# A change to a kernel

A Trainium2 kernel in Tile for eight cores. Each change is traced through the code before it is run; then its result is given, and at the end why.

## The inputs

From the reference program:

~~~python
kernel_name = 'mk_adaln_ffn_d1_seqx_r8_b09360'
~~~

The reference program's inputs, by name, type and shape, before any split over the cores:

~~~text
x: bfloat16 [4, 256, 256]
cond_1024: bfloat16 [4, 128]
L0_cond_W3: bfloat16 [128, 256]
L0_cond_b3: bfloat16 [256]
L0_cond_W2: bfloat16 [256, 256]
L0_cond_b2: bfloat16 [256]
L0_ffn_ln_w: bfloat16 [256]
L0_ffn_ff_ln_w: bfloat16 [256]
L0_ffn_wq: bfloat16 [256, 2048]
L0_ffn_wk: bfloat16 [256, 512]
L0_ffn_wv: bfloat16 [256, 512]
L0_ffn_wo: bfloat16 [2048, 256]
L0_ffn_wg: bfloat16 [256, 16]
L0_ffn_w1: bfloat16 [16, 256, 256]
L0_ffn_w3: bfloat16 [16, 256, 256]
L0_ffn_w2: bfloat16 [16, 256, 256]
~~~

## The kernel

This version passes the check below.

~~~python
from contextlib import ExitStack
import ml_dtypes
import numpy as np
import concourse.bass as bass
import concourse.tile as tile
from concourse import mybir
F32 = mybir.dt.float32
BF = mybir.dt.bfloat16
ACT = mybir.ActivationFunctionType
ALU = mybir.AluOpType
AX = mybir.AxisListType
NEG = -1.0e30
PAD = -3.0e38
EPS = 1e-05
def input_shard_spec():
    ab = ("core_a", "core_b")
    return {"x": (ab, None, None), "cond_1024": (ab, None)}
def _tokens(par):
    own, oth = np.arange(128) * 2 + par, np.arange(128) * 2 + 1 - par
    return own, np.concatenate([oth[0:64], own[0:64], oth[64:128], own[64:128]])
def _mask(par):
    own, tok = _tokens(par)
    return np.where(tok[None, 0:128] <= own[0:64, None], 0.0, NEG).astype(np.float32)
def _const_core():
    half = 32
    inv = (1.0 / 150000.0 ** (np.arange(half, dtype=np.float32) / np.float32(half))).astype(np.float32)
    ang = np.arange(256, dtype=np.float32)[:, None] * inv[None, :]
    cos, sin = np.cos(ang).astype(np.float32), np.sin(ang).astype(np.float32)
    tab = np.concatenate([cos, cos, -sin, sin], 1)
    res = []
    for par in range(2):
        own, tok = _tokens(par)
        res.append(np.concatenate([tab[tok[0:128]], tab[tok[128:256]], tab[own] / 8.0, np.tile(_mask(par), (2, 1))], 1))
    return np.concatenate(res, 0).astype(ml_dtypes.bfloat16)
def _const_pick():
    res = np.zeros((4, 32, 2, 128), np.float32)
    for c in range(2):
        res[:, c, c] = 1.0
    return res.reshape(128, 256).astype(ml_dtypes.bfloat16)
def kernel(tc: tile.TileContext, ins: dict, outs: list) -> None:
    nc = tc.nc
    out = outs[0]
    x = ins["x"]
    cc_dram = nc.inline_tensor(_const_core(), name="cc_tab")
    pk_dram = nc.inline_tensor(_const_pick(), name="pk_tab")
    with ExitStack() as es:
        cp = es.enter_context(tc.sbuf_pool(name="cp", bufs=1))
        wp = es.enter_context(tc.sbuf_pool(name="wp", bufs=2))
        ps = es.enter_context(tc.psum_pool(name="ps", bufs=1))
        turn = [0]
        def bank(tag, shape, dt=F32, n=None):
            if n is None:
                n = turn[0]
                turn[0] += 1
            else:
                n += base
            return ps.tile(shape, dt, name="t_" + tag, tag=f"bank{n % 8}", bufs=1)
        def row(key):
            return ins[key][:].rearrange("(o n) -> o n", o=1)
        rows = cp.tile([1, 5, 256], BF, name="rows")
        w3c = cp.tile([128, 256], BF, name="w3c")
        x_sb = cp.tile([128, 2, 256], BF, name="x_sb")
        w2c = cp.tile([128, 2, 256], BF, name="w2c")
        condT = cp.tile([128, 1], BF, name="condT")
        nc.sync.dma_start(x_sb[:], x[0, :, :].rearrange("(t p) n -> p t n", p=128))
        nc.sync.dma_start(condT[:], ins["cond_1024"][:, :].rearrange("o p -> p o"))
        nc.sync.dma_start(w3c[:], ins["L0_cond_W3"][:, :])
        nc.sync.dma_start(w2c[:], ins["L0_cond_W2"][:, :].rearrange("(k p) n -> p k n", p=128))
        cols = cp.tile([128, 2, 2, 1], BF, name="cols")
        def load_col(j, key):
            nc.sync.dma_start(cols[:, j], ins[key][:].rearrange("(k p o) -> p k o", p=128, o=1))
        load_col(0, "L0_cond_b2")
        wk = cp.tile([128, 2, 512], BF, name="wk")
        nc.sync.dma_start(wk[:], ins["L0_ffn_wk"][:, :].rearrange("(k p) n -> p k n", p=128))
        load_col(1, "L0_ffn_ln_w")
        wq = [cp.tile([128, 2, 512], BF, name=f"wq{b}") for b in range(4)]
        wqv = ins["L0_ffn_wq"][:, :].rearrange("(k p) (b n) -> b p k n", p=128, b=4)
        for b in range(2):
            nc.sync.dma_start(wq[b][:], wqv[b])
        nc.sync.dma_start(rows[:, 2, :], row("L0_cond_b2"))
        wv = cp.tile([128, 2, 512], BF, name="wv")
        nc.sync.dma_start(wv[:], ins["L0_ffn_wv"][:, :].rearrange("(k p) n -> p k n", p=128))
        for b in range(2, 4):
            nc.sync.dma_start(wq[b][:], wqv[b])
        nc.sync.dma_start(rows[:, 4, :], row("L0_ffn_ff_ln_w"))
        wg = cp.tile([128, 2, 16], BF, name="wg")
        nc.sync.dma_start(wg[:], ins["L0_ffn_wg"][:, :].rearrange("(k p) n -> p k n", p=128))
        wo = cp.tile([128, 16, 256], BF, name="wo")
        nc.sync.dma_start(wo[:], ins["L0_ffn_wo"][:, :].rearrange("(k p) n -> p k n", p=128))
        wm = {}
        for q in range(4):
            for key in ("w1", "w3", "w2"):
                wm[key, q] = cp.tile([128, 4, 2, 256], BF, name=f"{key}_{q}")
                for k in range(2):
                    nc.sync.dma_start(
                        wm[key, q][:, :, k, :],
                        ins["L0_ffn_" + key][4 * q : 4 * q + 4, 128 * k : 128 * k + 128, :].rearrange("e p n -> p e n"),
                    )
        es.enter_context(tc.manual_schedule(engines={mybir.EngineType.PE, mybir.EngineType.Activation, mybir.EngineType.DVE, mybir.EngineType.Pool}))
        ones = cp.tile([128, 128], BF, name="ones")
        nc.vector.memset(ones[:], 1.0)
        nc.scalar.preload_act_table_set("natural_log_exp_and_others")
        epsc = cp.tile([128, 1], F32, name="epsc")
        nc.vector.memset(epsc[:], EPS)
        frac = cp.tile([128, 1], BF, name="frac")
        nc.vector.memset(frac[:], 1.0 / 256.0)
        apar = nc.scalar.partition_id() % 2
        ident = cp.tile([128, 128], BF, name="ident")
        nc.gpsimd.dma_start(rows[:, 1, :], row("L0_cond_b3"))
        nc.gpsimd.memset(ident[:], 0.0)
        nc.gpsimd.affine_select(ident[:], ident[:], pattern=[[-1, 128]], compare_op=ALU.not_equal, fill=1.0, base=0, channel_multiplier=1)
        gpar = nc.gpsimd.partition_id() % 2
        cc = cp.tile([128, 512], BF, name="cc")
        nc.gpsimd.dma_start(cc[:], cc_dram[bass.ds(gpar * 128, 128), :])
        picks = cp.tile([128, 2, 128], BF, name="picks")
        nc.gpsimd.dma_start(picks[:].rearrange("p h k -> p (h k)"), pk_dram[:, :])
        shift = cp.tile([128, 128], BF, name="shift")
        nc.gpsimd.memset(shift[:], 0.0)
        nc.gpsimd.affine_select(shift[:], shift[:], pattern=[[-1, 128]], compare_op=ALU.not_equal, fill=1.0, base=-64, channel_multiplier=1)
        nident = cp.tile([128, 128], BF, name="nident")
        nc.gpsimd.memset(nident[:], 0.0)
        nc.gpsimd.affine_select(nident[:], nident[:], pattern=[[-1, 128]], compare_op=ALU.not_equal, fill=-1.0, base=0, channel_multiplier=1)
        x_own = cp.tile([128, 256], BF, name="x_own")
        nc.gpsimd.dma_start(x_own[:, None, :], x[0, :, :].rearrange("(p two) n -> p two n", two=2)[:, bass.ds(gpar, 1), :])
        rhs = [cp.tile([128, 192], BF, name=f"rhs{j}") for j in range(2)]
        mx = [cp.tile([128, 2, 2, 32], BF, name=f"mx{j}") for j in range(2)]
        for j in range(2):
            nc.vector.memset(mx[j][:], 0.0)
        v_sb = cp.tile([128, 2, 8, 64], BF, name="v_sb")
        lg = cp.tile([128, 32], F32, name="lg")
        nc.vector.memset(lg[:], PAD)
        t8 = cp.tile([128, 8], F32, name="t8")
        nc.vector.memset(t8[:], PAD)
        one1 = ones[0:1, 0:1]
        near = cc[:, 384:512]
        def keep_warm(n, w=4, b=None):
            pw = bank("b", [128, w, 128], n=b)
            for _ in range(n):
                nc.tensor.matmul(pw[:], lhsT=ones[:], rhs=ones[:, None, :].broadcast_to([128, w, 128]), start=True, stop=True)
        keep_warm(4)
        keep_warm(1, 2)
        pxt = bank("a", [128, 2, 256], BF)
        for t in range(2):
            for k in range(2):
                nc.tensor.transpose(pxt[:, k, 128 * t : 128 * t + 128], x_sb[:, t, 128 * k : 128 * k + 128], ident[:])
        xT = cp.tile([128, 2, 256], BF, name="xT")
        pxv = pxt[:].rearrange("p k (q two) -> p k two q", two=2)
        nc.scalar.copy(xT[:, :, None, 64:192], pxv[:, :, bass.ds(apar, 1), :])
        nc.scalar.copy(
            xT[:].rearrange("p k (r i) -> p k r i", r=4)[:, :, 0:4:3, :],
            pxv[:, :, bass.ds(apar * (-1) + 1, 1), :].rearrange("p k two (r i) -> p k (two r) i", r=2),
        )
        pvs = bank("a", [128, 2])
        for k in range(2):
            for t in range(2):
                nc.tensor.matmul(pvs[:, k : k + 1], lhsT=x_sb[:, t, 128 * k : 128 * k + 128], rhs=frac[:], start=(t == 0), stop=(t == 1))
        keep_warm(1, 1)
        pq = bank("o", [128, 2])
        for k in range(2):
            nc.tensor.matmul(pq[:, k : k + 1], lhsT=w3c[:, 128 * k : 128 * k + 128], rhs=condT[:], start=True, stop=False)
            nc.tensor.matmul(pq[:, k : k + 1], lhsT=rows[:, 1, 128 * k : 128 * k + 128], rhs=one1, start=False, stop=True)
        qe = cp.tile([128, 2], F32, name="qe")
        nc.vector.tensor_scalar(qe[:], pq[:], 0.0, 256.0, ALU.max, ALU.mult)
        keep_warm(5, 1)
        w2s = cp.tile([128, 2, 256], BF, name="w2s")
        s2 = cp.tile([128, 2], BF, name="s2")
        nc.vector.tensor_tensor(s2[:], pvs[:], qe[:], ALU.mult)
        for k in range(2):
            nc.vector.tensor_scalar(w2s[:, k, :], w2c[:, k, :], qe[:, k : k + 1], None, ALU.mult)
        cT = cp.tile([128, 2, 256], BF, name="cT")
        hT = cp.tile([128, 2, 256], BF, name="hT")
        sq = cp.tile([128, 2, 256], BF, name="sq")
        pct = [bank("a", [128, 256]) for _ in range(2)]
        def c_mm(m):
            for k in range(2):
                nc.tensor.matmul(pct[m][:], lhsT=w2s[:, k, 128 * m : 128 * m + 128], rhs=xT[:, k, :], start=(k == 0), stop=(k == 1))
        pbs = bank("o", [128, 2])
        for m in range(2):
            for k in range(2):
                nc.tensor.matmul(pbs[:, m : m + 1], lhsT=w2c[:, k, 128 * m : 128 * m + 128], rhs=s2[:, k : k + 1], start=(k == 0), stop=(k == 1))
        bcol = cp.tile([128, 2], F32, name="bcol")
        nc.vector.tensor_tensor(bcol[:], pbs[:], cols[:, 0, :, 0], ALU.add)
        lncol = cp.tile([128, 2], F32, name="lncol")
        nc.vector.tensor_copy(lncol[:], cols[:, 1, :, 0])
        keep_warm(1, 1)
        c_mm(0)
        c_mm(1)
        pco = bank("a", [128, 256])
        for k in range(2):
            nc.tensor.matmul(pco[:], lhsT=xT[:, k, 64:192], rhs=w2s[:, k, :], start=(k == 0), stop=False)
            nc.tensor.matmul(pco[:], lhsT=s2[:, k : k + 1].broadcast_to([128, 128]), rhs=w2c[:, k, :], start=False, stop=False)
        nc.scalar.activation(cT[:, 0, :], pct[0][:], ACT.Relu, bias=bcol[:, 0:1])
        nc.vector.tensor_scalar(cT[:, 1, :], pct[1][:], bcol[:, 1:2], 0.0, ALU.add, ALU.max)
        nc.scalar.activation(hT[:, 0, :], cT[:, 0, :], ACT.Copy, scale=lncol[:, 0:1])
        nc.vector.tensor_scalar(hT[:, 1, :], cT[:, 1, :], lncol[:, 1:2], None, ALU.mult)
        nc.scalar.activation(sq[:, 0, :], cT[:, 0, :], ACT.Square)
        nc.vector.tensor_tensor(sq[:, 1, :], cT[:, 1, :], cT[:, 1, :], ALU.mult)
        hTo = hT[:, :, 64:192]
        q_sb = [cp.tile([128, 4, 128], BF, name=f"q_sb{b}") for b in range(4)]
        qf = [cp.tile([128, 8, 64], BF, name=f"qf{b}") for b in range(4)]
        qr = [cp.tile([128, 8, 64], BF, name=f"qr{b}") for b in range(4)]
        def key_tile(t):
            return [(slice(0, 128), slice(0, 128))] if t == 0 else [(slice(0, 64), slice(192, 256)), (slice(64, 128), slice(128, 192))]
        def keyed(w, t):
            pt = bank("b", [128, 8, 64])
            for k in range(2):
                for rows_o, cols in key_tile(t):
                    nc.tensor.matmul(pt[rows_o], lhsT=hT[:, k, cols], rhs=w[:, k, :], start=(k == 0), stop=(k == 1))
            return pt
        pk = [keyed(wk, 0)]
        pss = bank("o", [128, 3])
        for t in range(3):
            for rows_o, cols in key_tile(t) if t < 2 else [(slice(0, 128), slice(64, 192))]:
                for k in range(2):
                    nc.tensor.matmul(pss[rows_o, t : t + 1], lhsT=sq[:, k, cols], rhs=ones[:, 0:1], start=(k == 0), stop=(k == 1))
        kb = cp.tile([128, 2, 8, 64], BF, name="kb")
        nc.vector.tensor_copy(kb[:, 0], pk[0][:])
        lms = cp.tile([128, 3], F32, name="lms")
        nc.scalar.activation(lms[:], pss[:], ACT.Ln, bias=epsc[:], scale=1.0 / 256.0)
        rinv = cp.tile([128, 3], F32, name="rinv")
        nc.scalar.activation(rinv[:], lms[:], ACT.Exp, scale=-0.5)
        def proj_mms(b):
            pqh = bank("a", [128, 8, 64])
            for k in range(2):
                nc.tensor.matmul(pqh[:], lhsT=hTo[:, k, :], rhs=wq[b][:, k, :], start=(k == 0), stop=(k == 1))
            return pqh
        def proj_out(b, pqh):
            nc.scalar.copy(qf[b][:], pqh[:])
        def proj(b):
            proj_out(b, proj_mms(b))
        proj(0)
        pk.append(keyed(wk, 1))
        nc.tensor.matmul(pco[:], lhsT=ones[0:1, 0:128], rhs=rows[:, 2, :], start=False, stop=True)
        nc.scalar.copy(kb[:, 1], pk[1][:])
        tab = cp.tile([128, 3, 2, 64], BF, name="tab")
        for t in (2, 0, 1):
            nc.vector.tensor_scalar(tab[:, t].rearrange("p c d -> p (c d)"), cc[:, 128 * t : 128 * t + 128], rinv[:, t : t + 1], None, ALU.mult)
        kk = cp.tile([128, 2, 8, 64], BF, name="kk")
        kT = [cp.tile([128, 2, 256], BF, name=f"kT{b}") for b in range(4)]
        def rope_k(g0, n, parts=(0, 1), e2=nc.vector):
            gs = slice(g0, g0 + n)
            if 1 not in parts:
                kcu[g0] = [wp.tile([128, 2, n, 64], BF, name=f"{nm}_{g0}", bufs=1) for nm in ("kc", "ku")]
            elif 0 in parts:
                kcu[g0] = [wp.tile([128, 2, n, 64], BF, name=nm) for nm in ("kc", "ku")]
            kc, ku = kcu[g0]
            if 0 in parts:
                nc.vector.tensor_tensor(kc[:], kb[:, :, gs, :], tab[:, 0:2, None, 0, :].broadcast_to([128, 2, n, 64]), ALU.mult)
                for ts in (slice(0, 1), slice(1, 2)) if e2 is nc.gpsimd else (slice(0, 2),):
                    for lo, hi in ((0, 32), (32, 0)):
                        sin = tab[:, ts, None, 1, lo : lo + 32].broadcast_to([128, ts.stop - ts.start, n, 32])
                        e2.tensor_tensor(ku[:, ts, :, lo : lo + 32], kb[:, ts, gs, hi : hi + 32], sin, ALU.mult)
            if 1 in parts:
                nc.vector.tensor_tensor(kk[:, :, gs, :], kc[:], ku[:], ALU.add)
        kcu = {}
        def trans_k(b, copy=nc.scalar.copy, n=None):
            pkt = bank("o", [128, 2, 256], BF, n)
            for j in range(2):
                for t in range(2):
                    for i in range(2):
                        nc.tensor.transpose(pkt[64 * i : 64 * i + 64, j, 128 * t : 128 * t + 128], kk[:, t, 2 * b + j, :], ident[:])
            copy(kT[b][:], pkt[:])
        pT = {}
        oT = [cp.tile([128, 4, 128], BF, name=f"oT{b}") for b in range(4)]
        def rope_q(b, fast, parts=(0, 1, 2), qc=None, qu=None):
            e = nc.vector if fast else nc.gpsimd
            if 0 in parts:
                qc = wp.tile([128, 8, 64], BF, name="qc")
                e.tensor_tensor(qc[:], qf[b][:], tab[:, 2, None, 0, :].broadcast_to([128, 8, 64]), ALU.mult)
            if 1 in parts:
                qu = wp.tile([128, 8, 64], BF, name="qu")
                e.tensor_tensor(qu[:, :, 0:32], qf[b][:, :, 32:64], tab[:, 2, None, 1, 0:32].broadcast_to([128, 8, 32]), ALU.mult)
                e.tensor_tensor(qu[:, :, 32:64], qf[b][:, :, 0:32], tab[:, 2, None, 1, 32:64].broadcast_to([128, 8, 32]), ALU.mult)
            if 2 in parts:
                e.tensor_tensor(qr[b][:], qc[:], qu[:], ALU.add)
            return qu if parts == (1,) else qc
        def trans_q_mms(b, n=None):
            pqt = bank("o", [128, 4, 128], BF, n)
            for c in range(4):
                nc.tensor.transpose(pqt[:, c, :], qr[b][:, 2 * c : 2 * c + 2, :], ident[:])
            return pqt
        def trans_q(b, n=None):
            nc.scalar.copy(q_sb[b][:], trans_q_mms(b, n)[:])
        def halves(i):
            return slice(64 * i, 64 * i + 64)
        def scores_near(b, n0=None, n1=None):
            p1 = [bank("a", [128, 4, 128], n=n) for n in (n0, n1)]
            for i, pick in ((0, ident), (1, shift)):
                nc.tensor.matmul(p1[i][:], lhsT=pick[halves(i), :], rhs=near[halves(i), None, :].broadcast_to([64, 4, 128]), start=True, stop=False)
            for c in range(4):
                for i in range(2):
                    nc.tensor.matmul(p1[i][:, c, :], lhsT=q_sb[b][halves(i), c, :], rhs=kT[b][halves(i), c // 2, 0:128], start=False, stop=(c == 3))
            m = mx[b % 2]
            for i in range(2):
                nc.vector.tensor_reduce(m[:, :, i, 0:2], p1[i][:].rearrange("p (g c) k -> p g c k", c=2), axis=AX.X, op=ALU.max)
        def scores_far(b, n=None):
            m = mx[b % 2]
            m1 = wp.tile([128, 4], BF, name="m1")
            m1s = wp.tile([128, 4], BF, name="m1s")
            p1b = bank("a", [128, 4, 128], n=n)
            if True:
                nc.tensor.matmul(p1b[:], lhsT=ident[:], rhs=near[:, None, :].broadcast_to([128, 4, 128]), start=True, stop=False)
            for c in range(4):
                for i in range(2):
                    nc.tensor.matmul(p1b[halves(i), c, :], lhsT=q_sb[b][halves(i), c, 64:128], rhs=kT[b][halves(i), c // 2, 128:256], start=False, stop=(c == 3))
            far = p1b
            nc.vector.tensor_reduce(m1[:], far[:], axis=AX.X, op=ALU.max)
            nc.vector.tensor_copy(m1s[64:128, :], m1[0:64, :])
            for i, far_max in ((1, m1), (0, m1s)):
                nc.vector.tensor_tensor(m[64:128, :, i, 0:2], m[64:128, :, i, 0:2], far_max[64:128, :].rearrange("p (g c) -> p g c", c=2), ALU.max)
        def trans_max(b, n):
            pm = bank("o", [128, 192], n=n)
            flat = mx[b % 2][:].rearrange("p g i c -> p (g i c)")
            nc.tensor.matmul(pm[:, 0:128], lhsT=flat, rhs=nident[:], start=True, stop=True)
            nc.tensor.matmul(pm[:, 128:192], lhsT=flat, rhs=nident[:, 64:128], start=True, stop=True)
            nc.vector.tensor_copy(rhs[b % 2][:], pm[:])
        p2s = {}
        def exps_main(b, g):
            if g == 0:
                p2s[b] = [[bank("b", [128, 2, 192], n=2 * gg + i) for i in range(2)] for gg in range(2)]
            p2 = p2s[b][g]
            cs = slice(2 * g, 2 * g + 2)
            for i in range(2):
                nc.tensor.matmul(p2[i][:, :, 0:128], lhsT=kT[b][halves(i), g, 0:128], rhs=q_sb[b][halves(i), cs, :], start=True, stop=False)
            for i in range(2):
                nc.tensor.matmul(p2[i][:, :, 128:192], lhsT=kT[b][halves(i), g, 128:256], rhs=q_sb[b][halves(i), cs, 64:128], start=False, stop=False)
            for i in range(2):
                nc.tensor.matmul(
                    p2[i][:].rearrange("p c (r q) -> p c r q", q=64)[:, :, 0:3:2, :],
                    lhsT=near[halves(i), :],
                    rhs=ident[halves(i), None, None, halves(i)].broadcast_to([64, 2, 2, 64]),
                    start=False,
                    stop=False,
                )
        def exps(b):
            pT[b] = wp.tile([128, 2, 2, 2, 192], BF, name="pT")
            for c in range(2):
                for j in range(4):
                    rows_j = slice(32 * j, 32 * j + 32)
                    nc.tensor.matmul(p2s[b][j // 2][j % 2][:, c, :], lhsT=picks[rows_j, c, :], rhs=rhs[b % 2][rows_j, :], start=False, stop=(c == 1), tile_position=(32 * j, 0))
            for g in range(2):
                for i in range(2):
                    nc.scalar.activation(pT[b][:, g, i], p2s[b][g][i][:], ACT.Exp)
        def values(b, n0, n1, g0=0, n=2):
            pr = bank("o", [128, 2 * n, 128], n=n0)
            po = bank("o", [128, 2 * n, 128], n=n1)
            for g in range(g0, g0 + n):
                cs = slice(2 * (g - g0), 2 * (g - g0) + 2)
                for dst, lhs in ((pr, lambda far: ones[:, 0:64]), (po, lambda far: v_sb[:, far, 2 * b + g, :])):
                    for far in range(2):
                        ks = slice(128 * far, 128 + 64 * far)
                        for i in range(2):
                            nc.tensor.matmul(dst[halves(i), cs, 64 * far : 128], lhsT=lhs(far), rhs=pT[b][:, g, i, :, ks], start=(g == g0 and far == 0), stop=(g == g0 + n - 1 and far == 1))
            return oT[b][:, 2 * g0 : 2 * g0 + 2 * n, :], po, pr
        def inverted(*sums):
            logs = []
            for dst, po, pr in sums:
                logs.append(wp.tile(list(pr.shape), F32, name="ln_s"))
                nc.scalar.activation(logs[-1][:], pr[:], ACT.Ln)
            out_s = []
            for (dst, po, pr), ln_s in zip(sums, logs):
                rb = wp.tile(list(pr.shape), BF, name="rb")
                nc.scalar.activation(rb[:], ln_s[:], ACT.Exp, scale=-1.0)
                out_s.append((dst, po, rb))
            return out_s
        def scaled(dst, po, rb):
            nc.vector.tensor_tensor(dst, po[:], rb[:], ALU.mult)
        def cols(k):
            return slice(128 * k, 128 * k + 128)
        def wo_sum(b, cs):
            for c in cs:
                for k in range(2):
                    nc.tensor.matmul(px2[k][:], lhsT=oT[b][:, c, :], rhs=wo[:, 4 * b + c, cols(k)], start=False, stop=(b == 3 and c == 3))
        def load_v_mms(t):
            return keyed(wv, t)
        def load_v_out(t, pv):
            nc.scalar.activation(v_sb[:, t], pv[:], ACT.Copy, scale=rinv[:, t : t + 1])
        qc0 = rope_q(0, True, (0,))
        qu0 = rope_q(0, True, (1,))
        rope_k(0, 2, (0,), nc.gpsimd)
        rope_q(0, True, (2,), qc0, qu0)
        rope_k(0, 2, (1,), nc.gpsimd)
        proj(1)
        rope_q(1, False)
        c_own = cp.tile([128, 256], F32, name="c_own")
        nc.scalar.activation(c_own[:], pco[:], ACT.Relu)
        load_v_mm = [load_v_mms(0)]
        pj2 = proj_mms(2)
        trans_q(0)
        rope_k(2, 2, (0,))
        trans_k(0, nc.vector.tensor_copy)
        rope_k(2, 2, (1,))
        load_v_out(0, load_v_mm[0])
        proj_out(2, pj2)
        rope_q(2, False)
        rope_k(4, 4, (0,))
        proj(3)
        rope_q(3, False)
        scores_near(0)
        scores_far(0)
        c_hi = cp.tile([128, 256], BF, name="c_hi")
        c_lo = cp.tile([128, 256], BF, name="c_lo")
        nc.gpsimd.tensor_copy(c_hi[:], c_own[:])
        nc.gpsimd.tensor_tensor(c_lo[:], c_own[:], c_hi[:], ALU.subtract)
        trans_k(1)
        load_v_out(1, load_v_mms(1))
        trans_q(1)
        rope_k(4, 4, (1,))
        base = turn[0]
        res = None
        exps_main(0, 0)
        for b in range(4):
            trans_max(b, (4, 7, 6, 6)[b])
            exps_main(b, 1)
            if b < 3:
                scores_near(b + 1, *((7, 6), (6, 5), (4, 5))[b])
            else:
                px2 = [bank("a", [128, 128], n=n) for n in (7, 5)]
                for part, first in ((c_hi, True), (c_lo, False)):
                    for k in range(2):
                        nc.tensor.matmul(px2[k][:], lhsT=ident[:], rhs=part[:, cols(k)], start=first, stop=False)
                wo_sum(0, range(4))
            exps(b)
            if b < 3:
                scores_far(b + 1, (5, 7, 6)[b])
            if res:
                scaled(*res)
            if b == 0:
                trans_k(2, n=4)
            if b == 1:
                trans_q(3, 6)
            if b == 3:
                pf = bank("a", [128, 256], n=6)
                nc.tensor.matmul(pf[:], lhsT=ones[0:1, 0:128], rhs=rows[:, 4, :], start=True, stop=True)
                ffw = cp.tile([128, 256], BF, name="ffw")
                nc.vector.tensor_copy(ffw[:], pf[:])
            if b < 3:
                exps_main(b + 1, 0)
            if b == 0:
                trans_k(3, nc.vector.tensor_copy, 7)
                trans_q(2, 6)
            if b < 3:
                (res,) = inverted(values(b, *((5, 4), (5, 7), (5, 4))[b]))
        wo_sum(1, range(2))
        res = [inverted(t)[0] for t in [values(3, *((4, 6), (0, 1))[g], g, 1) for g in range(2)]]
        wo_sum(1, range(2, 4))
        wo_sum(2, range(4))
        for g in range(2):
            scaled(*res[g])
            wo_sum(3, range(2 * g, 2 * g + 2))
        keep_warm(1, 4, 2)
        h2 = cp.tile([128, 256], BF, name="h2")
        junk = cp.tile([128, 256], BF, name="junk")
        ss2 = cp.tile([128, 2], F32, name="ss2")
        eps_b = cp.tile([128, 1], F32, name="eps_b")
        for k in range(2):
            nc.vector.tensor_tensor(h2[:, cols(k)], px2[k][:], ffw[:, cols(k)], ALU.mult)
            nc.scalar.activation(junk[:, cols(1 - k)], px2[1 - k][:], ACT.Square, accum_out=ss2[:, 1 - k : 2 - k])
            if k == 0:
                nc.gpsimd.tensor_scalar(eps_b[:], ss2[:, 1:2], 1.0 / 256.0, epsc[:], ALU.mult, ALU.add)
        lms2 = cp.tile([128, 1], F32, name="lms2")
        nc.scalar.activation(lms2[:], ss2[:, 0:1], ACT.Ln, bias=eps_b[:], scale=1.0 / 256.0)
        ri2 = cp.tile([128, 1], F32, name="ri2")
        nc.scalar.activation(ri2[:], lms2[:], ACT.Exp, scale=-0.5)
        nc.scalar.preload_act_table_set("silu_and_others")
        h2u = cp.tile([128, 2, 128], BF, name="h2u")
        for k in range(2):
            pu = bank("o", [128, 128], BF, n=(3, 6)[k])
            nc.tensor.transpose(pu[:], h2[:, 128 * k : 128 * k + 128], ident[:])
            nc.vector.tensor_copy(h2u[:, k, :], pu[:])
        xx = cp.tile([128, 256], F32, name="xx")
        nc.vector.tensor_tensor(xx[:, cols(0)], px2[0][:], x_own[:, cols(0)], ALU.add)
        diag = cp.tile([128, 128], BF, name="diag")
        nc.vector.tensor_scalar(diag[:], ident[:], ri2[:], None, ALU.mult)
        nc.vector.tensor_tensor(xx[:, cols(1)], px2[1][:], x_own[:, cols(1)], ALU.add)
        h2T = cp.tile([128, 2, 128], BF, name="h2T")
        ribc = cp.tile([128, 128], BF, name="ribc")
        sg = {}
        acc2 = cp.tile([128, 256], F32, name="acc2")
        mine = cp.tile([128, 256], BF, name="mine")
        hg = cp.tile([128, 6, 2, 128], BF, name="hg")
        def up_mms(e0, n, n1, n3, between=None):
            pp = {}
            for key, at in (("w1", n1), ("w3", n3)):
                if between and key == "w3":
                    between()
                pp[key] = bank("a", [128, 2 * n, 128], n=at)
                order = [(k, i) for k in range(2) for i in range(2 * n)] if e0 <= 2 else [(k, i) for i in range(2 * n) for k in range(2)]
                for k, i in order:
                    e, hc = e0 + i // 2, i % 2
                    h = hg[:, e - 10, k, :] if key == "w3" and e >= 10 else (h2T if e0 else h2u)[:, k, :]
                    if e0 == 0 and key == "w3" and (k, i) == order[2]:
                        normalise()
                    if e0 == 2 and key == "w1" and (k, i) == order[4]:
                        route()
                    first, last = (k, i) == order[0], (k, i) == order[-1]
                    nc.tensor.matmul(pp[key][:, i, :], lhsT=wm[key, e // 4][:, e % 4, k, 128 * hc : 128 * hc + 128], rhs=h, start=first, stop=last)
            return pp
        def up_silu(e0, n, pp):
            si = wp.tile([128, 2 * n, 128], BF, name="si", bufs=3)
            nc.scalar.activation(si[:], pp["w1"][:], ACT.Silu)
            return si
        def up_gated(e0, n, pp, si):
            sg[e0] = wp.tile([128, 2 * n, 128], BF, name="sg", bufs=4)
            nc.vector.tensor_tensor(sg[e0][:], pp["w3"][:], si[:], ALU.mult)
        def up(e0, n, n1, n3):
            pp = up_mms(e0, n, n1, n3)
            up_gated(e0, n, pp, up_silu(e0, n, pp))
        pys = {}
        def down(e0, n, *banks):
            for e in range(e0, e0 + n):
                pys[e] = bank("o", [128, 256], n=banks[e - e0]) if e <= 10 else pys[10]
                for hc in range(2):
                    nc.tensor.matmul(pys[e][:], lhsT=sg[e0][:, 2 * (e - e0) + hc, :], rhs=wm["w2", e // 4][:, e % 4, hc, :], start=(hc == 0 and e <= 10), stop=(hc == 1 and (e < 10 or e == 15)))
        def add_up(e0):
            for e in (e0, e0 + 1):
                g = gate[:, e : e + 1]
                if e % 2 == 0:
                    nc.vector.scalar_tensor_tensor(xx[:], pys[e][:], g, xx[:], ALU.mult, ALU.add)
                elif e == 1:
                    nc.scalar.activation(acc2[:], pys[e][:], ACT.Copy, scale=g)
                else:
                    yg = wp.tile([128, 256], F32, name="yg", bufs=3)
                    nc.scalar.activation(yg[:], pys[e][:], ACT.Copy, scale=g)
                    nc.gpsimd.tensor_tensor(acc2[:], acc2[:], yg[:], ALU.add)
        every = cp.tile([128, 8, 256], BF, name="every")
        cgs = ExitStack()
        cg = cgs.enter_context(tc.collective(replica_groups=[list(range(8))], shared_outs=[every[:]], sems=2))
        close_cg = cgs.close
        pris = []
        def normalise():
            pri = bank("o", [128, 128], n=0)
            nc.tensor.matmul(pri[:], lhsT=ones[:], rhs=diag[:], start=True, stop=True)
            pris.append(pri)
            for k in range(2):
                ph2 = bank("o", [128, 128], n=(2, 5)[k])
                nc.tensor.matmul(ph2[:], lhsT=h2[:, 128 * k : 128 * k + 128], rhs=diag[:], start=True, stop=True)
                nc.vector.tensor_copy(h2T[:, k, :], ph2[:])
        def route():
            for k in range(2):
                nc.tensor.matmul(plg[:], lhsT=h2T[:, k, :], rhs=wg[:, k, :], start=(k == 0), stop=(k == 1))
        pp0 = up_mms(0, 2, 4, 1)
        nc.vector.tensor_copy(ribc[:], pris[0][:])
        rib4 = ribc[:, None, :].broadcast_to([128, 4, 128])
        hid0 = cp.tile([128, 4, 128], F32, name="hid0")
        nc.vector.tensor_tensor(hid0[:], pp0["w1"][:], rib4, ALU.mult)
        si0 = wp.tile([128, 4, 128], BF, name="si", bufs=3)
        nc.scalar.activation(si0[:], hid0[:], ACT.Silu)
        plg = bank("o", [128, 16], n=3)
        pp = {2: up_mms(2, 2, 6, 5), 4: up_mms(4, 2, 0, 2), 6: up_mms(6, 2, 7, 3)}
        nc.vector.tensor_copy(lg[:, 0:16], plg[:])
        top = cp.tile([128, 8], F32, name="top")
        nc.vector.max(top[:], lg[:, 0:16])
        nm = cp.tile([128, 1], F32, name="nm")
        nc.vector.tensor_scalar(nm[:], top[:, 0:1], -0.5, None, ALU.mult)
        th = cp.tile([128, 16], F32, name="th")
        nc.scalar.activation(th[:], lg[:, 0:16], ACT.Tanh, bias=nm[:], scale=0.5)
        si = {e0: up_silu(e0, 2, pp[e0]) for e0 in (2, 4, 6)}
        nc.vector.tensor_copy(t8[:, 0:4], top[:, 0:4])
        zap = cp.tile([128, 32], F32, name="zap")
        nc.vector.match_replace(zap[:], t8[:], lg[:], 3.0e38)
        si0r = cp.tile([128, 4, 128], BF, name="si0r")
        nc.vector.tensor_tensor(si0r[:], si0[:], rib4, ALU.mult)
        up_gated(0, 2, pp0, si0r)
        den = cp.tile([128, 16], F32, name="den")
        nc.vector.tensor_scalar(den[:], th[:], -1.0, 1.0, ALU.mult, ALU.add)
        sel = cp.tile([128, 16], F32, name="sel")
        nc.vector.tensor_tensor(sel[:], zap[:, 0:16], lg[:, 0:16], ALU.not_equal)
        rden = cp.tile([128, 16], F32, name="rden")
        nc.vector.reciprocal(rden[:], den[:])
        ge = cp.tile([128, 16], F32, name="ge")
        nc.vector.scalar_tensor_tensor(ge[:], th[:], 1.0, rden[:], ALU.add, ALU.mult)
        gs = cp.tile([128, 16], F32, name="gs")
        gsum = cp.tile([128, 1], F32, name="gsum")
        nc.vector.scalar_tensor_tensor(gs[:], ge[:], 1.0, sel[:], ALU.mult, ALU.mult, accum_out=gsum[:])
        up_gated(2, 2, pp[2], si[2])
        gr = cp.tile([128, 1], F32, name="gr")
        nc.vector.reciprocal(gr[:], gsum[:])
        gate_b = cp.tile([128, 6], BF, name="gate_b")
        nc.vector.tensor_scalar(gate_b[:], gs[:, 10:16], gr[:], None, ALU.mult)
        gate = cp.tile([128, 16], F32, name="gate")
        nc.vector.tensor_scalar(gate[:], gs[:], gr[:], None, ALU.mult)
        down(0, 2, 4, 6)
        up_gated(4, 2, pp[4], si[4])
        pp[8] = up_mms(8, 2, 7, 5)
        down(2, 2, 0, 1)
        up_gated(6, 2, pp[6], si[6])
        add_up(0)
        si[8] = up_silu(8, 2, pp[8])
        gbc = cp.tile([128, 6, 128], BF, name="gbc")
        for js, n in ((slice(0, 2), 6), (slice(2, 6), 2)):
            pg = bank("o", [128, js.stop - js.start, 128], n=n)
            for j in range(js.start, js.stop):
                nc.tensor.matmul(pg[:, j - js.start, :], lhsT=gate_b[:, j : j + 1].broadcast_to([128, 128]), rhs=ident[:], start=True, stop=True)
            nc.scalar.copy(gbc[:, js], pg[:])
        def pre_gate(js):
            nc.vector.tensor_tensor(hg[:, js], h2T[:, None].broadcast_to([128, js.stop - js.start, 2, 128]), gbc[:, js, None, :].broadcast_to([128, js.stop - js.start, 2, 128]), ALU.mult)
        def middle():
            down(4, 2, 4, 7)
            pre_gate(slice(0, 2))
            add_up(2)
            up_gated(8, 2, pp[8], si[8])
        pp[10] = up_mms(10, 2, 3, 0, middle)
        pre_gate(slice(2, 6))
        up_gated(10, 2, pp[10], up_silu(10, 2, pp[10]))
        down(6, 2, 6, 1)
        add_up(4)
        up(12, 2, 2, 5)
        down(8, 2, 4, 7)
        add_up(6)
        add_up(8)
        up(14, 1, 3, 0)
        up(15, 1, 2, 5)
        down(10, 2, 1, None)
        nc.vector.tensor_tensor(xx[:], xx[:], acc2[:], ALU.add)
        down(12, 2)
        down(14, 1)
        down(15, 1)
        nc.vector.tensor_tensor(mine[:], pys[15][:], xx[:], ALU.add)
        for half, recv in enumerate(cg.sems):
            rows_h = slice(64 * half, 64 * half + 64)
            cg.remote_dma_broadcast_einops(every[rows_h], mine[rows_h], remote_sem=recv, repeat="R p f -> S p R f")
        for half, recv in enumerate(cg.sems):
            cg.wait_inc(recv, 16, acquire=[every[64 * half : 64 * half + 64]])
        close_cg()
        ov = out[:, :, :].rearrange("b (p two) n -> p b (two n)", two=2)
        ev = every[:].rearrange("p (b two) n -> p b (two n)", two=2)
        nc.sync.dma_start(out=ov[0:64], in_=ev[0:64])
        nc.sync.dma_start(out=ov[64:128], in_=ev[64:128])
~~~

## The check

Each version is built for the chip and then run in the instruction-level simulator with its race detector on. The run must end, and the outputs must be finite and agree with the reference within bounds. A version can fail by a data race, a semaphore race, a deadlock, NaN or inf, wrong values, a read of memory that it has not written, or a refusal by the build. The simulator fills memory that was never written with NaN and refuses most reads of bytes that still belong to an earlier tile. Tile gives a tile its slot at its first write; tiles of one tag take their slots in the order in which the code first writes them, while other ready work may be reordered; a deadlock over slots is found when the kernel is built.

## Change 1, to the kernel above

~~~diff
--- before.py
+++ after.py
@@ -559,20 +559,20 @@
         nc.vector.tensor_copy(t8[:, 0:4], top[:, 0:4])
         zap = cp.tile([128, 32], F32, name="zap")
         nc.vector.match_replace(zap[:], t8[:], lg[:], 3.0e38)
+        sel = cp.tile([128, 16], F32, name="sel")
+        nc.gpsimd.tensor_tensor(sel[:], zap[:, 0:16], lg[:, 0:16], ALU.not_equal)
+        num = cp.tile([128, 16], F32, name="num")
+        nc.gpsimd.scalar_tensor_tensor(num[:], th[:], 1.0, sel[:], ALU.add, ALU.mult)
+        den = cp.tile([128, 16], F32, name="den")
+        nc.vector.tensor_scalar(den[:], th[:], -1.0, 1.0, ALU.mult, ALU.add)
         si0r = cp.tile([128, 4, 128], BF, name="si0r")
         nc.vector.tensor_tensor(si0r[:], si0[:], rib4, ALU.mult)
-        up_gated(0, 2, pp0, si0r)
-        den = cp.tile([128, 16], F32, name="den")
-        nc.vector.tensor_scalar(den[:], th[:], -1.0, 1.0, ALU.mult, ALU.add)
-        sel = cp.tile([128, 16], F32, name="sel")
-        nc.vector.tensor_tensor(sel[:], zap[:, 0:16], lg[:, 0:16], ALU.not_equal)
         rden = cp.tile([128, 16], F32, name="rden")
         nc.vector.reciprocal(rden[:], den[:])
-        ge = cp.tile([128, 16], F32, name="ge")
-        nc.vector.scalar_tensor_tensor(ge[:], th[:], 1.0, rden[:], ALU.add, ALU.mult)
+        up_gated(0, 2, pp0, si0r)
         gs = cp.tile([128, 16], F32, name="gs")
         gsum = cp.tile([128, 1], F32, name="gsum")
-        nc.vector.scalar_tensor_tensor(gs[:], ge[:], 1.0, sel[:], ALU.mult, ALU.mult, accum_out=gsum[:])
+        nc.vector.scalar_tensor_tensor(gs[:], num[:], 1.0, rden[:], ALU.mult, ALU.mult, accum_out=gsum[:])
         up_gated(2, 2, pp[2], si[2])
         gr = cp.tile([128, 1], F32, name="gr")
         nc.vector.reciprocal(gr[:], gsum[:])
~~~

### Trace

1. The diff, hunk line by line.
- `sel` moves up and goes from `nc.vector.tensor_tensor` to `nc.gpsimd.tensor_tensor`, op `ALU.not_equal`, on `zap[:, 0:16]` and `lg[:, 0:16]`.
- `num` is a new `cp` tile [128, 16] F32, written by `nc.gpsimd.scalar_tensor_tensor` from `th` and `sel`.
- `den` moves ahead of `si0r`; `rden` moves ahead of `up_gated(0, 2, pp0, si0r)`, which now follows it.
- `ge` is removed; `gs` now takes `num` and `rden` instead of `ge` and `sel`, still with `accum_out=gsum`.
- No semaphore, PSUM tag, bank number or loop count changes. `num` replaces `ge` byte for byte (64 B per partition).

2. Arithmetic. Before: `ge = (th + 1) * rden`, then `gs = (ge * 1) * sel`. After: `num = (th + 1) * sel`, then `gs = (num * 1) * rden`. For one expert with th = -0.2 and sel = 1: den = 1.2, so both forms give 0.8 / 1.2. With sel = 0 both give 0. Only rounding can differ. `gsum` still sums `gs` over 16 columns.

3. Can `rden` become inf and turn 0 * inf into NaN? `nm` is -0.5 * `top[:, 0:1]` and `th` is Tanh(0.5 * lg + nm), so its argument is at most about 0. Then `den = -th + 1` lies near 1 to 2, and the reciprocal stays finite.

4. First reads of each name. `zap` is written whole, 32 columns, by `match_replace` directly before `sel`; `lg[:, 0:16]` is written by `nc.vector.tensor_copy(lg[:, 0:16], plg[:])`. `th` is written on ScalarE after `nm`, several lines before `num`. `sel` is written in full before `num` reads it. Every operand has a writer earlier in the code, under that name, and `ge` has no remaining reader.

5. Cross-engine ordering. `zap` passes VectorE to GpSimd, `th` ScalarE to GpSimd, `num` GpSimd to VectorE. These are ordinary tile accesses outside any critical section, so Tile tracks the read-after-write pairs and emits the waits. The `sel` to `num` pair is GpSimd to GpSimd through SBUF. The Trainium skill warns that consecutive Pool instructions are no barrier between the Q7 cores when one reads partitions that another core wrote. Here both instructions cover partitions 0–127 with the same start, so core k reads only its own partitions 16k to 16k+15. That hazard does not apply.

6. Could the manual order deadlock? VectorE now runs match_replace, den, si0r, rden, up_gated(0), gs. `den` waits for `th`; `th` needs `nm` and `lg`, both earlier on VectorE. ScalarE issues `si0`, `th`, then the three Silus for 2, 4 and 6. GpSimd's earlier work includes the rope, `c_hi`/`c_lo` and `eps_b`, all upstream. `num` needs only `th` and `sel`; `gs` then waits for `num`. No arrow returns from `gs` to any of these.

7. Does the later `up_gated(0)` block a bank that `th` needs? pp0 holds banks 4 and 1. Meanwhile pp[2], pp[4] and pp[6] use 6/5, 0/2 and 7/3. The next writer of bank 4 is `down(0, 2, 4, 6)`, after this block on PE; bank 1 comes back in `down(2, 2, 0, 1)`. `plg` on bank 3 is released by the `lg` copy, which precedes `den`. Neither `th` nor `num` waits on those reuses.

8. Slot order. The `sg` tag has bufs=4, and its first writes remain 0, 2, 4, 6. `si` has bufs=3: si0, si[2] and si[4] fill it, and si[6] waits for the `si0r` read. Does `si0r` wait on si[6]? It needs `si0` and `ribc`; ahead of it stands `den`, which needs `th`, issued before the Silus. GpSimd needs none of these slots. The chain runs forward.

9. Operand legality. All GpSimd operands are SBUF F32 tiles, so the no-PSUM rule holds. Scalar 1.0 is an immediate. The kernel already runs `tensor_tensor` and `tensor_scalar` on GpSimd, and `affine_select` with `not_equal`. Whether Pool accepts `scalar_tensor_tensor`, or `not_equal` in `tensor_tensor`, the Trainium skill does not say; that remains open for the build. The accumulator form stays on VectorE, in F32.

10. Weighing. Data, order, slots and arithmetic close. The remaining exposure is a build refusal of the two new Pool instruction forms, which no printed line settles. The riskiest new access is `num` reading `sel` on GpSimd, closed by the wait that Tile emits for this tracked read-after-write pair. The forecast is a pass, with refusal as the main alternative.

Verdict before the run: it passes the check (chance of passing: 62 in 100).

### Result

The version was refused by the build.

~~~text
AssertionError: tensor_tensor on nc.gpsimd: not_equal with in0 dt.float32, in1 dt.float32 and out dt.float32 has no Pool-engine datapath: with a floating-point out the Pool engine runs only pow, or add, subtract and mult on floating-point inputs (neuron-cc: NCC_IBIR766 "the Pool engine only supports pow/add/subtract/mult for float TensorTensor", or NCC_IXCG966 / NCC_IXCG083 when in0 is a 32- or 64-bit integer); use nc.vector.tensor_tensor
~~~

## Trying a fix

The message names a `tensor_tensor` on `nc.gpsimd` with `not_equal` and float32 for both inputs and the output. For a floating-point output, Pool runs only pow, or add, subtract and mult. The only such line is the one writing `sel` from `zap[:, 0:16]` and `lg[:, 0:16]`; change 1 moved it off VectorE. Step 9 left this form open. The older `not_equal` uses on Pool are `affine_select`, another instruction. The comparison must return to `nc.vector`, as the message advises. `num` can stay on Pool. Its `scalar_tensor_tensor` stands after the refused line, so the message says nothing of it. As (th + 1) * sel equals th * sel + sel, two float32 `tensor_tensor` instructions, mult and add, which the message permits, remove that doubt too.

~~~diff
--- before.py
+++ after.py
@@ -561,7 +561,8 @@
         nc.vector.match_replace(zap[:], t8[:], lg[:], 3.0e38)
         sel = cp.tile([128, 16], F32, name="sel")
-        nc.gpsimd.tensor_tensor(sel[:], zap[:, 0:16], lg[:, 0:16], ALU.not_equal)
+        nc.vector.tensor_tensor(sel[:], zap[:, 0:16], lg[:, 0:16], ALU.not_equal)
         num = cp.tile([128, 16], F32, name="num")
-        nc.gpsimd.scalar_tensor_tensor(num[:], th[:], 1.0, sel[:], ALU.add, ALU.mult)
+        nc.gpsimd.tensor_tensor(num[:], th[:], sel[:], ALU.mult)
+        nc.gpsimd.tensor_tensor(num[:], num[:], sel[:], ALU.add)
         den = cp.tile([128, 16], F32, name="den")
         nc.vector.tensor_scalar(den[:], th[:], -1.0, 1.0, ALU.mult, ALU.add)
~~~

VectorE already ran this comparison in the passing kernel, and Pool keeps `num` with permitted operators. `sel` is 0 or 1, so the product is exact and the sum is th + 1 or 0. The new in-place `num` pair covers the same partitions on the same cores, as the `acc2` update does. No tile is added. `sel` needs only `zap` and `lg`, so no wait runs backwards. A second fault hidden by the refusal is the main risk, and a small one. Chance of passing: 91 in 100.

The patched version passed the check.

The run confirms that the two edits, to `sel` and to `num`, together pass the check; the patched version was not run on a chip. The patch cures the fault by removing the refused instruction. It gives up the Pool placement of `sel`, so only `num` stays there, now as two instructions. The edit to `num` was not separated from the one to `sel`: whether the build takes `scalar_tensor_tensor` on Pool is still unknown, and that rewrite is not proven necessary.

## Why change 1 failed

The rule that decides the case comes from the message: an operation that VectorE runs on given dtypes need not have a Pool datapath on the same dtypes. Before the change the comparison stood on `nc.vector`, and that engine choice alone protected it. The refusal comes while the version is built, so no order of events is involved and nothing was simulated.

On a chip. The build refuses this version, so no program exists and nothing reaches a chip.

The trace in hindsight. Step 9 stopped short. It listed "`tensor_tensor` and `tensor_scalar` on GpSimd, and `affine_select` with `not_equal`" as if engine and operation could be vouched for separately. It then left the pair open, and step 10 forecast a pass over it.

The printed kernel never puts a comparison in a Pool `tensor_tensor`. There it uses `ALU.mult` and `ALU.add` in the rope code, `ALU.subtract` for `c_lo` and `ALU.add` for `acc2`. The Trainium skill's "Trainium Architecture — The Big Picture" lists compare under VectorE. That list does not forbid it on Pool, but it was a reason to give the moved comparison more weight.

Step 10 did name refusal of the two new Pool forms as the main alternative, so the place was found and the weight was wrong. Steps 2 and 5 hold on the arithmetic and on the Pool partition ranges.

To carry over. When a change moves a `tensor_tensor` from VectorE to GpSimd, check the operation together with the dtypes: by the message, a floating-point out on Pool allows only pow, or add, subtract and mult on floating-point inputs. The same operation in another Pool instruction, such as `affine_select`, is no evidence.
